# A change to a kernel

A Trainium2 kernel in raw Bass. Each change is traced through the code before it is run; then its result is given, and at the end why.

## The inputs

From the reference program:

~~~python
kernel_name = 'mk_xattn_ffn_d2_seqx_r8_fd53e4'
~~~

The reference program's inputs, by name, type and shape:

~~~text
x: float32 [4, 256, 256]
ctx_1024: float32 [4, 256, 128]
fside_BxSx2_0: float32 [4, 256, 2]
L0_xattn_in_proj_w: float32 [256, 128]
L0_xattn_conv_w: float32 [256, 1, 4]
L0_xattn_conv_b: float32 [256]
L0_xattn_x_proj_w: float32 [40, 256]
L0_xattn_dt_proj_w: float32 [256, 8]
L0_xattn_dt_proj_b: float32 [256]
L0_xattn_A_log: float32 [256, 16]
L0_xattn_D: float32 [256]
L0_ffn_w_gate: float32 [8, 256]
L0_ffn_w1: float32 [8, 704, 256]
L0_ffn_w2: float32 [8, 256, 704]
L0_ffn_w3: float32 [8, 704, 256]
L1_xattn_Wq: float32 [256, 256]
L1_xattn_Wkv: float32 [128, 512]
L1_xattn_Wout: float32 [256, 256]
L1_xattn_bout: float32 [256]
L1_ffn_ln_w: float32 [256]
L1_ffn_ln_b: float32 [256]
L1_ffn_W1: float32 [1024, 256]
L1_ffn_b1: float32 [1024]
L1_ffn_W2: float32 [256, 1024]
L1_ffn_b2: float32 [256]
~~~

## The kernel

This version passes the check below. Parts that the changes do not touch are left out, as marked.

~~~python
from contextlib import ExitStack
from functools import partial
import numpy as np
import concourse.bass as bass
from concourse import mybir
P = 128
B, L, H = 4, 256, 256
T = B * L
NT = T // P
CTX = 128
DI, NST, DTR, TAPS = 256, 16, 8, 4
ND = DI // P
PADL = L + TAPS - 1
# ... lines 14 to 17 left out
NHEAD, HD = 32, 8
HPU = 4
UNITS = B * NHEAD // HPU
HS = 32
# ... lines 22 to 28 left out
F32, BF16, F16 = mybir.dt.float32, mybir.dt.bfloat16, mybir.dt.float16
I32, U32 = mybir.dt.int32, mybir.dt.uint32
# ... lines 31 to 34 left out
LOG1P_SCALE = 0.0052326242
def _columns(*sizes):
    at, out = 0, {}
    for name, n in sizes:
        out[name] = (at, at + n)
        at += n
    return out, at
MIX, MIX_N = _columns(("in_proj", DI), ("x_proj", ND * (96 + DTR)), ("conv_w", ND * TAPS),
                      ("conv_b", ND), ("dt_b", ND), ("skip", ND), ("a_log", ND * NST))
CON, CON_N = _columns(("ident", P), ("lut", LUTN), ("lut_key", LUTN), ("expert_order", NT * E),
                      ("tile_index", SLOT_TILES + 1), ("ones", E), ("freq", NT * 8), ("rope_sign", NT * 8))
# ... lines 46 to 52 stand in the diff
def skewed(eng, count, stages, turn=2):
    late = max(s for s, _ in stages)
    first = late + late % 2 + turn
    loops = (count - first) // turn
    if loops < 2:
        loops = 0
    def peeled(r):
        for s, stage in stages:
            if 0 <= r - s < count:
                stage(r - s, (r - s) % turn)
    for r in range(first):
        peeled(r)
    if loops:
        with eng.Fori(0, loops) as v:
            for j in range(turn):
                for s, stage in stages:
                    stage(v * turn + (first + j - s), (first + j - s) % turn)
    for r in range(first + turn * loops, count + late):
        peeled(r)
# ... lines 72 to 76 left out
def build(nc, x, ctx_t, mix, dt_proj, route, w13, w2, late, ffn_w1, ffn_w2, con, con16, bc_select, ident_b, out,
# ... lines 78 to 80 left out
    with ExitStack() as ctx:
        def sb(name, shape, dt=F32):
            return ctx.enter_context(nc.sbuf_tensor(name, shape, dt))
        def sem(name):
            return ctx.enter_context(nc.semaphore(name))
        ps = ctx.enter_context(nc.psum_tensor("ps", [P, 8, 512], F32))
# ... lines 87 to 94 left out
        cons16 = sb("constants16", [P, 3 * P], F16)
# ... lines 96 to 114 left out
        w13h = weights[:, 0:E * W13E].bitcast(F16).rearrange("p (e m k n two) -> p e m k n two", e=E, m=2, k=2, two=2)
        chunks = weights[:, 0:E * W13E].rearrange("p (i n) -> p i n", n=SPLIT)
        chunks_h = weights[:, 0:E * W13E].bitcast(F16).rearrange("p (i n two) -> p i n two", n=SPLIT, two=2)
        NSPLIT = E * W13E // SPLIT
        w2s = weights[:, E * W13E:].rearrange("p (e j n) -> p e j n", e=E, j=KI)
        class Carve:
            def __init__(self, base, at=0):
                self.base, self.at = base, at
            def __call__(self, n, dt=F32):
                words = n if dt in (F32, I32, U32) else (n + 1) // 2
# ... lines 125 to 132 left out
        ident16, before16, ones16 = (cons16[:, i * P:(i + 1) * P] for i in range(3))
# ... lines 134 to 156 left out
        in_x, in_mix, in_misc, in_con, in_late, in_ffnw, out_done, zeroed = map(
            sem, ("in_x", "in_mix", "in_misc", "in_con", "in_late", "in_ffnw", "out_done", "zeroed"))
        in_w13, in_w13_next, in_w2, w_scaled, w_hi, w_lo_dve, w_lo_pool, w_placed, row_low = map(
            sem, ("in_w13", "in_w13_next", "in_w2", "w_scaled", "w_hi", "w_lo_dve", "w_lo_pool", "w_placed", "row_low"))
        in_ffn2 = sem("in_ffn2")
        ln_stats, ln_mv, ln_sd, ln_out, ln_chain = map(sem, ("ln_stats", "ln_mv", "ln_sd", "ln_out", "ln_chain"))
        dve_step, act_step = sem("dve_step"), sem("act_step")
        zero_pad, proj_mm, proj_copied, conv_done, u_done = map(
            sem, ("zero_pad", "proj_mm", "proj_copied", "conv_done", "u_done"))
        xproj_mm, bc_top, dtl_copied, dt_mm, sp_parts, bc_split, dt_ready, a_ready = map(
            sem, ("xproj_mm", "bc_top", "dtl_copied", "dt_mm", "sp_parts", "bc_split", "dt_ready", "a_ready"))
        b_mm, c_mm, c_copied, decay_done, drive_done, scan_done, prod_done, y_mm = map(
            sem, ("b_mm", "c_mm", "c_copied", "decay_done", "drive_done", "scan_done", "prod_done", "y_mm"))
        gate_done, gated, yt_mm, mixed = map(sem, ("gate_done", "gated", "yt_mm", "mixed"))
        xnt_mm, xnt_copied, logit_mm, picked, rank_mm, slots_ready, scattered = map(
            sem, ("xnt_mm", "xnt_copied", "logit_mm", "picked", "rank_mm", "slots_ready", "scattered"))
        wt_mm, wt_copied, wquant = map(sem, ("wt_mm", "wt_copied", "wquant"))
        row_in = [sem(f"row_in{i}") for i in range(2)]
        row_out = [sem(f"row_out{i}") for i in range(2)]
        row_mm, rowt_copied, up_mm, silu_done, h_done, ht_mm, ht_copied, down_mm, down_copied = map(
            sem, ("row_mm", "rowt_copied", "up_mm", "silu_done", "h_done", "ht_mm", "ht_copied", "down_mm",
                  "down_copied"))
        gathered = [sem(f"gathered{i}") for i in range(4)]
        combined = sem("combined")
        stack_zero, v_copied, roped, cast_hi, stacked, q_mm, rope_tab, sin_done = map(
            sem, ("stack_zero", "v_copied", "roped", "cast_hi", "stacked", "q_mm", "rope_tab", "sin_done"))
# ... lines 183 to 188 stand in the diff
            sem, ("bout_added", "bias_step", "bias_split", "f_rounded", "fy_done", "f2_rounded"))
        t1_mm, t1_copied, mx_mm, mx_done, t2_mm, t2_copied, s_mm, exp_done, v_unit = map(
            sem, ("t1_mm", "t1_copied", "mx_mm", "mx_done", "t2_mm", "t2_copied", "s_mm", "exp_done",
                  "v_unit"))
        pv_mm, o_copied, ot_mm, o_norm, at_mm, at_copied, wo_mm, attn_done = map(
            sem, ("pv_mm", "o_copied", "ot_mm", "o_norm", "at_mm", "at_copied", "wo_mm", "attn_done"))
        o_rec, fq_chain, f2_chain, hq_ready = map(
            sem, ("o_rec", "fq_chain", "f2_chain", "hq_ready"))
        hq_mm, hq_copied, f1_mm, gelu_done, fq_done, ft_mm, ft_copied, f2_mm, f2_done = map(
            sem, ("hq_mm", "hq_copied", "f1_mm", "gelu_done", "fq_done", "ft_mm", "ft_copied", "f2_mm",
                  "f2_done"))
# ... lines 200 to 202 left out
        mask16 = c(NT * E, F16)
# ... lines 204 to 212 left out
        xgt = [[c(2 * P, F16) for _ in range(2)] for _ in range(2)]
# ... lines 214 to 225 left out
        rounded = [c(SPLIT, F16) for _ in range(5)]
# ... lines 227 to 235 left out
        qst = c(UNITS * 2 * P, F16).rearrange("p (u t r) -> p u t r", u=UNITS, t=2)
        kst = c(UNITS * 2 * P, F16).rearrange("p (u t r) -> p u t r", u=UNITS, t=2)
        vst = c(UNITS * 2 * P).rearrange("p (u t r) -> p u t r", u=UNITS, t=2)
        rope_b = c(NT * H)
        orec = [c(4 * 2 * HPU) for _ in range(2)]
        rope_at = c.at
        rope_a = c(NT * H)
        xnt3 = c(2 * T).rearrange("p (k t) -> p k t", k=2)
        c = Carve(weights, rope_at)
        ost = c(UNITS * L).rearrange("p (u q) -> p u q", u=UNITS)
        bias_parts = c(F + H, BF16)
        bias_rem = c(F + H)
        thirty_second = c(P, BF16)
# ... lines 249 to 254 stand in the diff
        attnt = xnt3
        c = Carve(weights, late_end)
        xb = c(NT * H, BF16).rearrange("p (t h) -> p t h", t=NT)
        hn = c(NT * H)
        hb = c(NT * H, BF16)
        hqb = c(NT * H, BF16)
        hqt = c(2 * T, BF16).rearrange("p (k t) -> p k t", k=2)
        qs = [c(NT * H // BLK) for _ in range(4)]
        f1 = [c(F, BF16) for _ in range(2)]
        g1 = [c(F, BF16) for _ in range(2)]
        gy = [c(F, BF16) for _ in range(2)]
# ... lines 266 to 273 left out
        bank16 = [ps[:, b, :].bitcast(F16) for b in range(8)]
# ... lines 275 to 278 left out
        QD = 2
        def of_units(st, t):
            return st.rearrange("p (b g) t (j r) -> p b g t j r", b=B, r=HS)[:, t // 2, :, t % 2]
        @block.sync
        def _(sp):
# ... lines 284 to 292 left out
            if upto >= 2:
# ... lines 294 to 300 left out
                sp.dma_start(routed.rearrange("(i p) h -> p i h", p=P),
                             zrow[:].unsqueeze(1).broadcast_to([P, SLOT_TILES, H])).then_inc(zeroed, 16)
# ... lines 303 to 314 left out
                def load_rows(i, b):
                    need(sp, row_mm, i - 1)
                    sp.dma_start(xg[b], routed[bass.ds(i * P, P), :]).then_inc(row_in[b], 16)
                def store_rows(i, b):
                    sp.wait_ge(down_copied, i + 1)
                    sp.dma_start(expert_out[bass.ds(i * P, P), :], yrow[b]).then_inc(row_out[b], 16)
                skewed(sp, SLOT_TILES, [(0, load_rows), (3, store_rows)])
# ... lines 322 to 328 left out
            else:
                with sp.Fori(0, NT) as t:
                    sp.wait_ge(f2_done, t + 1)
                    sp.dma_start(out[bass.ds(t * P, P), :], xa[:, bass.ds(t, 1), :].rearrange("p a h -> p (a h)")) \
# ... lines 333 to 335 left out
        def _(pool):
# ... lines 337 to 346 left out
            for i in SPLIT_POOL:
                pool.wait_ge(w_hi, i + 1)
                nc.gpsimd.tensor_tensor(chunks_h[:, i, :, 1], chunks[:, i, :], rounded[i % 5], ALU.subtract) \
# ... lines 350 to 353 left out
            for t in range(NT):
                for s in range(2):
                    pool.indirect_dma_start(
                        routed, bass.IndirectOffsetOnAxis(ap=slots_i[:, s, t:t + 1].bitcast(U32), axis=0),
# ... lines 358 to 365 left out
            for t in range(NT):
                k = xn[:, t, :].rearrange("p (h r) -> p h r", r=HD)
                a = rope_s[:].rearrange("p (h r) -> p h r", r=HD)
                b = zrow[:].rearrange("p (h r) -> p h r", r=HD)
                cs = ang[:, 64 + t * 8:72 + t * 8].unsqueeze(1).broadcast_to([P, NHEAD, HD])
                sn = sin8[:, t * 8:t * 8 + 8].unsqueeze(1).broadcast_to([P, NHEAD, HD])
                rope_link(nc.gpsimd.tensor_tensor(a, k, cs, ALU.mult))
                rope_link(nc.gpsimd.tensor_tensor(b[:, :, 0::2], k[:, :, 1::2], sn[:, :, 0::2], ALU.mult))
                rope_link(nc.gpsimd.tensor_tensor(b[:, :, 1::2], k[:, :, 0::2], sn[:, :, 1::2], ALU.mult))
                ins = nc.gpsimd.tensor_tensor(k, a, b, ALU.add)
                ins.then_inc(k_roped, 1)
                pool.wait_ge(k_roped, t + 1)
            for b in range(2):
                pool.wait_ge(row_out[b], 16 * ((SLOT_TILES + 1 - b) // 2))
            pool.wait_ge(down_mm, SLOT_TILES)
            for t in range(NT):
                need(pool, combined, t - 3)
                for s in range(2):
                    pool.indirect_dma_start(
                        gat[t % 4][s], None, expert_out,
                        bass.IndirectOffsetOnAxis(ap=slots_i[:, s, t:t + 1].bitcast(U32), axis=0),
                        ).then_inc(gathered[t % 4], 16)
# ... lines 388 to 430 stand in the diff
            if upto < 4:
                return
            biases = late_s[:, LATE["b1"][0]:LATE["b2"][1]]
            pool.wait_ge(bout_added, 1)
            bias_chain = [0]
            def bias_link(ins):
                bias_chain[0] += 1
                ins.then_inc(bias_step, 1)
                pool.wait_ge(bias_step, bias_chain[0])
            bias_link(nc.gpsimd.tensor_copy(bias_parts[0:96, :], biases[0:96, :]))
            bias_link(nc.gpsimd.tensor_tensor(bias_rem[0:64, :], biases[0:64, :], bias_parts[0:64, :], ALU.subtract))
            bias_link(nc.gpsimd.tensor_copy(bias_parts[0:64, :], bias_rem[0:64, :]))
            bias_link(nc.gpsimd.tensor_tensor(bias_parts[0:32, :], bias_rem[0:32, :], bias_parts[0:32, :],
                                              ALU.subtract))
            nc.gpsimd.memset(thirty_second, 1.0 / 32).then_inc(bias_split, 1)
            def scale_f(t, b):
                pool.wait_ge(fy_done, t + 1)
                need(pool, ft_mm, t - 1)
                nc.gpsimd.tensor_tensor(gq[b].rearrange("p (n k) -> p n k", k=BLK),
                                        gy[b].rearrange("p (n k) -> p n k", k=BLK),
                                        fs[b][3].unsqueeze(2).broadcast_to([P, F // BLK, BLK]), ALU.mult) \
                  .then_inc(fq_done, 1)
            def finish(t, b):
                pool.wait_ge(f2_rounded, t + 1)
                nc.gpsimd.tensor_tensor(r4[b], f2[b], xb[:, t, :], ALU.add).then_inc(f2_chain, 1)
                pool.wait_ge(f2_chain, t + 1)
                nc.gpsimd.tensor_tensor(xa[:, t, :], xa[:, t, :], r4[b], ALU.add).then_inc(f2_done, 1)
            skewed(pool, NT, [(1, scale_f), (3, finish)])
        @block.tensor
        def _(pe):
            mm = nc.tensor.matmul
            pe.wait_ge(in_mix, 48)
            for d in range(ND):
                for h in range(2):
                    last = mm(ps[:, 2 * d + h, :], col(MIX, mixp, "in_proj", d * P, (d + 1) * P),
                              ctxt[:, h * 512:(h + 1) * 512], start=True, stop=True)
                last.then_inc(proj_mm, 1)
            for d in range(ND):
                pe.wait_ge(u_done, d + 1)
                for h in range(2):
                    uh = u[:, d, h * 512:(h + 1) * 512]
                    last = mm(ps[0:96 + DTR, 4 + h, :], col(MIX, mixp, "x_proj", d * (96 + DTR), (d + 1) * (96 + DTR)),
# ... lines 473 to 475 left out
            for d in range(ND):
                for h in range(2):
                    last = mm(ps[:, 2 * d + h, :], dtp[96:96 + DTR, d * P:(d + 1) * P],
# ... lines 479 to 484 left out
            def spread(k):
                n = k % NST
                need(pe, scan_done, k - 1)
                for h in range(2):
                    last = mm(driven(k)[:, h, :], sel[:, n * P:(n + 1) * P], bcst[:, h * 512:(h + 1) * 512],
# ... lines 490 to 492 left out
                for h in range(2):
                    last = mm(ps[:, 4 + h, :], sel[:, (NST + n) * P:(NST + n + 1) * P],
                              bcst[:, h * 512:(h + 1) * 512], start=True, stop=True)
                last.then_inc(c_mm, 1)
            def add_y(k):
# ... lines 498 to 501 left out
                for h in range(2):
                    last = mm(ps[:, 6 + h, :], ident, state[k % 4][:, h * 512:(h + 1) * 512],
# ... lines 504 to 507 left out
            for b in range(B):
                for h in range(2):
                    for d in range(ND):
                        last = nc.tensor.transpose(ps[:, b, h * H + d * P:h * H + (d + 1) * P],
                                                   mixed_y[d][:, b * L + h * P:b * L + (h + 1) * P], ident)
# ... lines 513 to 515 left out
            def transpose_normed(dst_banks, seen, halves=(0, 1)):
                for half in halves:
                    pe.wait_ge(ln_out, seen - (NT // 2 if half == 0 else 0))
                    for k in range(2):
                        for t in range(4):
                            last = nc.tensor.transpose(ps[:, dst_banks + 2 * k + half, t * P:(t + 1) * P],
                                                       xn[:, half * 4 + t, k * P:(k + 1) * P], ident)
# ... lines 523 to 525 left out
            for t in range(NT):
                pe.wait_ge(xnt_copied, 2 + t // 4 * 2)
                for k in range(2):
                    last = mm(ps[:, 0, t * E:(t + 1) * E], xnt[:, k, t * P:(t + 1) * P],
                              col(ROUTE, routep, "w_gate", k * E, (k + 1) * E),
                              start=(t == 0 and k == 0), stop=(t == NT - 1 and k == 1), skip_group_check=True)
            last.then_inc(logit_mm, 1)
            pe.wait_ge(picked, 1)
            mm(ps[:, 1, 0:NT * E], before16, mask16, start=True, stop=False, skip_group_check=True)
            for t in range(NT - 1):
                after = NT - 1 - t
                mm(ps[:, 1, (t + 1) * E:NT * E], ones16,
                   mask16[:, t * E:(t + 1) * E].unsqueeze(1).broadcast_to([P, after, E]),
                   start=False, stop=(t == NT - 2), skip_group_check=True)
            for t in range(NT):
                last = mm(ps[:, 2, 0:E], ones16, mask16[:, t * E:(t + 1) * E], start=(t == 0), stop=(t == NT - 1))
# ... lines 542 to 551 left out
            def project_ctx(g, bank, first, done):
                for t in range(2 * g, 2 * g + 2):
                    last = mm(ps[:, bank, (t % 2) * H:(t % 2 + 1) * H], ctxt[:, t * P:(t + 1) * P],
# ... lines 555 to 569 left out
            def expert_of(i):
                return pe.value_load(tile_expert[0:1, bass.ds(i, 1)], min_val=0, max_val=E - 1)
            def turn_rows(i, b):
                pe.wait_ge(row_in[b], (i // 2) * 16 + 16 if isinstance(i, int) else (i - b) * 8 + 16)
# ... lines 574 to 577 left out
            def up(i, b):
# ... lines 579 to 582 left out
                for m in range(2):
                    for k in range(2):
                        for n, (px, pw) in enumerate(parts):
                            for h in range(2):
                                last = mm(ps[:, 2 * m + h, 0:IC], xgt[b][px][:, k * P:(k + 1) * P],
                                          w13h[:, bass.ds(e, 1), m, k, h * IC:(h + 1) * IC, pw]
# ... lines 589 to 600 left out
            def down(i, b):
# ... lines 602 to 604 left out
                for j in range(KI):
                    w = min(P, I - j * P)
                    last = mm(ps[:, 7, 0:H], ht[b][0:w, j, :],
                              w2s[0:w, bass.ds(e, 1), j, :].rearrange("p a n -> p (a n)"),
                              start=(j == 0), stop=(j == KI - 1))
                last.then_inc(down_mm, 1)
            skewed(pe, SLOT_TILES, [(2, turn_h), (0, turn_rows), (1, up), (2, down)])
# ... lines 612 to 615 left out
            def project_q(g):
                pe.wait_ge(xnt_copied, 6 + g // 2 * 2)
                for t in range(2 * g, 2 * g + 2):
                    for k in range(2):
                        last = mm(ps[:, 4 + g, (t % 2) * H:(t % 2 + 1) * H], xnt3[:, k, t * P:(t + 1) * P],
# ... lines 621 to 627 left out
            pe.wait_ge(stacked, NT + QD)
            pe.wait_ge(q_raw, (NT - QD) // 2)
            pe.wait_ge(stack_ones, 1)
            def turn_qk(n, b):
                need(pe, t2_copied, n - 2)
                need(pe, t1_copied, n)
                for a, st in enumerate((qst, kst)):
                    for t in range(2):
                        last = mm(ps[:, 6, (2 * a + t) * P:(2 * a + t + 1) * P],
                                  st[:, bass.ds(n, 1), t, :].rearrange("p a r -> p (a r)"), ident16,
                                  start=(a + t == 0), stop=(a + t == 3), skip_group_check=True)
# ... lines 639 to 650 stand in the diff
                pe.wait_ge(t1_copied, n + 3 if not isinstance(n, int) else min(n + 3, UNITS))
                need(pe, t2_copied, n)
                for t in range(2):
                    last = mm(ps[:, 6, t * P:(t + 1) * P], qst[:, bass.ds(n, 1), t, :].rearrange("p a r -> p (a r)"),
                              ident16, start=(t == 0), stop=(t == 1), skip_group_check=True)
                last.then_inc(t2_mm, 1)
            def key_scores(n, b, heads):
# ... lines 658 to 673 stand in the diff
                need(pe, o_copied, n)
                for t in range(2):
                    for j in range(HPU):
                        last = mm(ps[j * HS:(j + 1) * HS, 7, 0:L], vu[b % 2][:, t, j * HS:(j + 1) * HS],
# ... lines 678 to 686 stand in the diff
            pe.wait_ge(mx_done, 2 * UNITS)
            def turn_o(g, k):
                need(pe, o_norm, 2 * g + k - 1)
                for w in range(4):
                    for t in range(2):
                        last = nc.tensor.transpose(ps[:, 2 * k + w // 2, (w % 2 * 2 + t) * P:(w % 2 * 2 + t + 1) * P],
                                                   ost[:, g * 8 + 4 * k + w, t * P:(t + 1) * P], ident)
                last.then_inc(ot_mm, 1)
            def turn_attn(g):
                pe.wait_ge(o_norm, 2 * g + 2)
                need(pe, at_copied, g - 1)
# ... lines 698 to 703 left out
            def project(g):
                pe.wait_ge(at_copied, g + 1)
                need(pe, attn_done, 2 * (g - 1))
                for t in range(2):
                    for k in range(2):
                        last = mm(ps[:, 6 + g % 2, t * H:(t + 1) * H], attnt[:, k, (2 * g + t) * P:(2 * g + t + 1) * P],
# ... lines 710 to 721 left out
            def turn_half(half):
                pe.wait_ge(hq_ready, half + 1)
                for k in range(2):
                    for t in range(4):
                        at = (4 * half + t) * H + k * P
                        last = nc.tensor.transpose(bankb[4 + 2 * half + k][:, t * P:(t + 1) * P], hqb[:, at:at + P],
                                                   identb[:])
                last.then_inc(hq_mm, 1)
            def bias(out, a, b):
                mm(out, thirty_second[0:96, :], bias_parts[0:96, a:b], start=True, stop=False)
# ... lines 732 to 735 left out
            def widen(t, b):
                if isinstance(t, int) and t == 2:
                    turn_half(1)
                if isinstance(t, int) and t == 4:
                    pe.wait_ge(hq_copied, 2)
                need(pe, f_rounded, t - 1)
                for h in range(2):
                    bias(ps[:, 2 * b + h, :], h * 512, (h + 1) * 512)
                    for k in range(2):
                        last = mm(ps[:, 2 * b + h, :], hqt[:, k, bass.ds(t * P, P)], w1q[:, k, h * 512:(h + 1) * 512],
                                  start=False, stop=(k == 1))
                last.then_inc(f1_mm, 1)
            def turn_f(t, b):
                pe.wait_ge(fq_done, t + 1)
                if isinstance(t, int) and t < 2:
# ... lines 751 to 756 left out
            def narrow(t, b):
# ... lines 758 to 760 left out
                for j in range(F // P):
                    last = mm(ps[:, 6 + b, 0:H], gqt[b][:, j, :], w2q[:, j, :], start=False, stop=(j == F // P - 1))
                last.then_inc(f2_mm, 1)
            skewed(pe, NT, [(0, widen), (3, narrow), (2, turn_f)])
        @block.scalar
        def _(act):
# ... lines 767 to 845 left out
            def copy_normed(dst, bank, seen, steps=range(4)):
                for i in steps:
                    half, k = i // 2, i % 2
                    act.wait_ge(xnt_mm, seen + i + 1)
                    A(dst[:, k, half * 512:(half + 1) * 512], ps[:, bank + 2 * k + half, :], ACT.Copy) \
# ... lines 851 to 858 left out
            for m, dst in enumerate((w1q, w2q)):
# ... lines 860 to 879 left out
            def copy_rows(i, b):
# ... lines 881 to 883 left out
                if isinstance(i, int) and i == 0:
# ... lines 885 to 898 left out
            skewed(act, SLOT_TILES, [(2, copy_ht), (0, copy_rows), (1, silus)])
            if upto < 3:
                return
            def cast_tile(st, src, second, t):
                dst = of_units(st, t)
                src = src.rearrange("p (g j r) -> p g j r", g=8, r=HD)
                A(dst[:, :, :, 0:8], src, ACT.Copy).then_inc(cast_hi, 1)
                A(dst[:, :, :, second:second + 8], src, ACT.Copy).then_inc(cast_hi, 1)
            act.wait_ge(down_mm, SLOT_TILES)
            A(vst.rearrange("p u t r -> p (u t) r"), ident.unsqueeze(1).broadcast_to([P, 2 * UNITS, P]), ACT.Copy,
# ... lines 909 to 913 left out
            def stack_v(first, last):
                for t in range(first, last):
                    A(of_units(vst, t)[:, :, :, 0:HD], vraw[:, t, :].rearrange("p (g j r) -> p g j r", g=8, r=HD),
                      ACT.Copy).then_inc(v_copied, 1)
            def save_q(g):
                act.wait_ge(q_mm, g + 1)
                A(rope_a[:, 2 * g * H:2 * (g + 1) * H], ps[:, 4 + g, :], ACT.Copy).then_inc(q_raw, 1)
# ... lines 921 to 923 left out
            for half in range(2):
                deviation(half * NT // 2, (half + 1) * NT // 2)
                copy_normed(xnt3, 0, 4, (2 * half, 2 * half + 1))
            act.wait_ge(stack_zero, 1)
            for t in range(QD):
                act.wait_ge(roped, t + 1)
                cast_tile(qst, rope_a[:, t * H:(t + 1) * H], 16, t)
# ... lines 931 to 935 left out
            def copy_q2(n, b):
                act.wait_ge(t2_mm, n + 1)
                need(act, s_mm, HPU * (n - 1))
                A(q2t[b % 2], ps[:, 6, 0:2 * P], ACT.Copy).then_inc(t2_copied, 1)
            def exps(n, b, heads):
                need(act, pv_mm, n - 1)
                for j in heads:
                    act.wait_ge(s_mm, HPU * n + (j + 1))
                    A(pexp[b % 2][:, 2 * j * L:2 * (j + 1) * L], ps[:, 4 + j % 2, :], ACT.Exp,
                      scale=float(1.0 / np.sqrt(HD))).then_inc(exp_done, 1)
            def copy_qk(n, b):
# ... lines 947 to 953 stand in the diff
            for g in range(B):
                act.wait_ge(at_mm, g + 1)
                A(attnt[:, :, g * L:(g + 1) * L], ps[:, 4 + g % 2, :].rearrange("p (k t) -> p k t", k=2), ACT.Copy) \
                    .then_inc(at_copied, 1)
            if upto < 4:
                return
            deviation(0, NT // 2)
            deviation(0, NT // 2)
            def copy_half(half):
                act.wait_ge(hq_mm, half + 1)
                for k in range(2):
                    last = A(hqt[:, k, half * 512:(half + 1) * 512], bankb[4 + 2 * half + k][:, 0:512], ACT.Copy)
# ... lines 966 to 973 left out
            def gelus(t, b):
# ... lines 975 to 977 left out
                if isinstance(t, int) and t == 1:
# ... lines 979 to 987 left out
            skewed(act, NT, [(0, round_f), (0, gelus), (2, copy_f), (3, round_f2)])
        @block.vector
        def _(dve):
# ... lines 991 to 1005 left out
            def ln_scale(tiles):
                dve.wait_ge(ln_sd, rounds[0])
                at = slice(tiles[0], tiles[-1] + 1)
                link(v.reciprocal(rs[:, at], sd[:, at]))
            def ln_apply(src, dst, tiles=range(NT), sums_too=False):
                ln_scale(tiles)
                for t in tiles:
                    outs[0] += 1
                    v.tensor_scalar(dst[:, t, :], src[:, t, :], mv[:, t, 0:1], rs[:, t:t + 1], ALU.subtract,
                                    ALU.mult).then_inc(ln_out, 1)
                if sums_too:
                    for i, t in enumerate(tiles):
                        dve.wait_ge(ln_out, outs[0] - len(tiles) + i + 1)
                        ln_sums(dst, t)
            def ln_apply_affine(src, between, dst, weight, bias, tiles):
                ln_scale(tiles)
                for t in tiles:
                    outs[0] += 1
                    v.scalar_tensor_tensor(out=between[:, t, :], in0=src[:, t, :], scalar=mv[:, t, 0:1],
                                           in1=weight, op0=ALU.subtract, op1=ALU.mult).then_inc(ln_out, 1)
                for i, t in enumerate(tiles):
                    dve.wait_ge(ln_out, outs[0] - len(tiles) + i + 1)
                    ins = v.scalar_tensor_tensor(out=dst[:, t, :], in0=between[:, t, :], scalar=rs[:, t:t + 1],
                                                 in1=bias, op0=ALU.mult, op1=ALU.add)
# ... lines 1030 to 1035 left out
            for d in range(ND):
# ... lines 1037 to 1039 left out
                link(v.tensor_scalar(acc, xpad[:, d, :, 0:L], w[0], None, ALU.mult))
                for k in range(1, TAPS - 1):
                    link(v.scalar_tensor_tensor(out=acc, in0=xpad[:, d, :, k:k + L], scalar=w[k], in1=acc,
                                                op0=ALU.mult, op1=ALU.add))
                v.scalar_tensor_tensor(out=acc, in0=xpad[:, d, :, TAPS - 1:], scalar=w[TAPS - 1], in1=acc,
                                       op0=ALU.mult, op1=ALU.add).then_inc(conv_done, 1)
# ... lines 1046 to 1049 left out
            link(v.tensor_tensor(rem[0:64, :], bc, bcst[0:64, :], ALU.subtract))
            link(v.tensor_copy(bcst[0:64, :], rem[0:64, :]))
            v.tensor_tensor(bcst[0:32, :], rem[0:32, :], bcst[0:32, :], ALU.subtract).then_inc(bc_split, 1)
            for d in range(ND):
                acc = sp_exp[:, d]
                for i, ((_, shift), sq) in enumerate(zip(LOG1P, sp_squares)):
                    dve.wait_ge(sp_squared, len(LOG1P) * d + (i + 1))
                    link(v.scalar_tensor_tensor(out=dts[:, d], in0=sq[:, d], scalar=shift, in1=acc, op0=ALU.add,
# ... lines 1058 to 1067 left out
            def scans(k):
# ... lines 1069 to 1071 left out
                v.tensor_tensor_scan(state[k % 4], decay[k % 4], driven(k).rearrange("p a n -> p (a n)"), 0.0,
                                     ALU.mult, ALU.add).then_inc(scan_done, 1)
# ... lines 1074 to 1082 left out
            def rests(chunk_numbers):
                for i in chunk_numbers:
                    dve.wait_ge(w_hi, i + 1)
                    v.scalar_tensor_tensor(out=chunks_h[:, i, :, 1], in0=chunks[:, i, :], scalar=WSCALE,
                                           in1=rounded[i % 5], op0=ALU.mult, op1=ALU.subtract).then_inc(w_lo_dve, 1)
# ... lines 1088 to 1145 left out
            link(v.scalar_tensor_tensor(out=key, in0=sh, scalar=float(E), in1=col(CON, cons, "expert_order"),
                                        op0=ALU.mult, op1=ALU.add))
            link(v.tensor_reduce(m_, v3(key), AX.X, ALU.max))
            link(v.tensor_tensor(v3(oh1), v3(key), over(m_), ALU.is_equal))
            link(v.scalar_tensor_tensor(out=key2, in0=oh1, scalar=-4096.0, in1=key, op0=ALU.mult, op1=ALU.add))
            link(v.tensor_reduce(m_, v3(key2), AX.X, ALU.max))
            link(v.tensor_tensor(v3(oh2), v3(key2), over(m_), ALU.is_equal))
            v.tensor_tensor(mask16, oh1, oh2, ALU.add).then_inc(picked, 1)
            link(v.tensor_tensor(tmp, oh2, sh, ALU.mult))
            link(v.tensor_reduce(k2_, v3(tmp), AX.X, ALU.add))
            lt = rt_lut.rearrange("p (t n) -> p t n", t=NT)
            link(v.tensor_tensor(lt, col(CON, cons, "lut_key").unsqueeze(1).broadcast_to([P, NT, LUTN]),
                                 k2_.unsqueeze(2).broadcast_to([P, NT, LUTN]), ALU.is_equal))
            link(v.tensor_tensor(lt, lt, col(CON, cons, "lut").unsqueeze(1).broadcast_to([P, NT, LUTN]), ALU.mult))
            link(v.tensor_reduce(ev, lt, AX.X, ALU.add))
            link(v.tensor_scalar(den, ev, 65536.0, None, ALU.add))
# ... lines 1162 to 1166 left out
            link(v.tensor_scalar(tiles, ps[:, 2, 0:E], 1.0 / P, (P - 1.0) / P - 0.5 + 0.5 / P, ALU.mult, ALU.add))
            link(v.tensor_scalar(tiles, tiles, MAGIC, -MAGIC, ALU.add, ALU.add))
            link(v.tensor_tensor_scan(upto_, col(CON, cons, "ones"), tiles, 0.0, ALU.mult, ALU.add))
            link(v.tensor_tensor(before, upto_, tiles, ALU.subtract))
            link(v.scalar_tensor_tensor(out=v3(pe_), in0=before.unsqueeze(1).broadcast_to([P, NT, E]),
                                        scalar=float(P), in1=v3(ps[:, 1, 0:NT * E]), op0=ALU.mult, op1=ALU.add))
            for s, oh in enumerate((oh1, oh2)):
                link(v.tensor_tensor(tmp, oh, pe_, ALU.mult))
                link(v.tensor_reduce(m_, v3(tmp), AX.X, ALU.add))
                link(v.tensor_copy(slots_i[:, s, :], m_))
            tx = texp.rearrange("p (i e) -> p i e", e=E)
            link(v.tensor_tensor(tx, col(CON, cons, "tile_index").unsqueeze(2).broadcast_to([P, SLOT_TILES + 1, E]),
                                 upto_.unsqueeze(1).broadcast_to([P, SLOT_TILES + 1, E]), ALU.is_ge))
            te = rt_lut[:, 0:SLOT_TILES + 1]
            link(v.tensor_reduce(te, tx, AX.X, ALU.add))
# ... lines 1182 to 1185 left out
            link(v.tensor_scalar(ang[:, 64:128], ang[:, 0:64], float(np.pi / 2), None, ALU.add))
            link(v.tensor_scalar(ang2[:], ang[:], float(1 / (2 * np.pi)), MAGIC, ALU.mult, ALU.add))
            link(v.tensor_scalar(ang2[:], ang2[:], -MAGIC, None, ALU.add))
            link(v.scalar_tensor_tensor(out=ang2[:], in0=ang2[:], scalar=float(-2 * np.pi), in1=ang[:], op0=ALU.mult,
                                        op1=ALU.add))
# ... lines 1191 to 1198 left out
            def rest_of_rows(i, b):
                dve.wait_ge(rowt_copied, i + 1)
                need(dve, up_mm, 2 * i - 2)
                v.tensor_tensor(xgt[b][1], ps[:, 6, 0:2 * P], xgt[b][0], ALU.subtract).then_inc(row_low, 1)
                if isinstance(i, int) and i == 0:
# ... lines 1204 to 1206 left out
            def copy_down(i, b):
                dve.wait_ge(down_mm, i + 1)
                need(dve, row_out[b], (i // 2) * 16 if isinstance(i, int) else (i - b) * 8)
                v.tensor_scalar(yrow[b], ps[:, 7, 0:H], 1.0 / WSCALE, None, ALU.mult).then_inc(down_copied, 1)
            skewed(dve, SLOT_TILES, [(0, rest_of_rows), (1, gate_h), (2, copy_down)])
            if upto >= 3:
                dve.wait_ge(down_mm, SLOT_TILES)
                link(v.memset(kst.rearrange("p u t r -> p (u t r)").bitcast(U32), 0))
                v.memset(kst.rearrange("p u t (j r) -> p (u t j) r", r=HS)[:, :, 24:25], -1.0).then_inc(stack_ones, 1)
            def low_halves(st, src, t, seen, low):
                dst = of_units(st, t)
                dve.wait_ge(cast_hi, seen)
                v.tensor_tensor(dst[:, :, :, low:low + 8], src.rearrange("p (g j r) -> p g j r", g=8, r=HD),
                                dst[:, :, :, 0:8], ALU.subtract).then_inc(stacked, 1)
            for t in range(NT):
                dve.wait_ge(gathered[t % 4], 32 * (t // 4 + 1))
                link(v.scalar_tensor_tensor(out=xa[:, t, :], in0=gat[t % 4][0], scalar=gate_w[:, 0, t:t + 1],
                                            in1=xa[:, t, :], op0=ALU.mult, op1=ALU.add))
                v.scalar_tensor_tensor(out=xa[:, t, :], in0=gat[t % 4][1], scalar=gate_w[:, 1, t:t + 1],
                                       in1=xa[:, t, :], op0=ALU.mult, op1=ALU.add).then_inc(combined, 1)
# ... lines 1227 to 1240 left out
            for t in range(QD + 1):
                if t < QD:
                    dve.wait_ge(q_mm, t // 2 + 1)
                    src = ps[:, 4 + t // 2, (t % 2) * H:(t % 2 + 1) * H].rearrange("p (h r) -> p h r", r=HD)
                    a = rope_a[:, t * H:(t + 1) * H].rearrange("p (h r) -> p h r", r=HD)
                    b = rope_b[:, t * H:(t + 1) * H].rearrange("p (h r) -> p h r", r=HD)
                    cs = ang[:, 64 + t * 8:72 + t * 8].unsqueeze(1).broadcast_to([P, NHEAD, HD])
                    sn = sin8[:, t * 8:t * 8 + 8].unsqueeze(1).broadcast_to([P, NHEAD, HD])
                    v.tensor_tensor(a, src, cs, ALU.mult)
                    v.tensor_tensor(b[:, :, 0::2], src[:, :, 1::2], sn[:, :, 0::2], ALU.mult)
                    link(v.tensor_tensor(b[:, :, 1::2], src[:, :, 0::2], sn[:, :, 1::2], ALU.mult))
                    v.tensor_tensor(a, a, b, ALU.add).then_inc(roped, 1)
                if t:
# ... lines 1254 to 1268 stand in the diff
                o = ps[:, 2 * k:2 * k + 2, :].rearrange("p a (u t j r) -> p (a u) t j r", t=2, u=2, r=HS)
                r = orec[k].rearrange("p (u t j) -> p u t j", t=2, j=HPU)
                for t in range(2):
                    v.reciprocal(r[:, :, t, :], o[:, :, t, :, HD]).then_inc(o_rec, 1)
                for t in range(2):
                    dve.wait_ge(o_rec, 2 * (2 * g + k) + t + 1)
                    last = v.tensor_tensor(
                        attn[:, t, g * 8 + 4 * k:g * 8 + 4 * k + 4, :].rearrange("p u (j r) -> p (u j) r", r=HD),
                        o[:, :, t, :, 0:HD], r[:, :, t, :].unsqueeze(3).broadcast_to([P, 4, HPU, HD]), ALU.mult)
                last.then_inc(o_norm, 1)
            for g in range(B):
# ... lines 1280 to 1282 left out
            def add_attn(t):
                dve.wait_ge(wo_mm, t // 2 + 1)
                v.tensor_tensor(xa[:, t, :], xa[:, t, :], ps[:, 6 + t // 2 % 2, (t % 2) * H:(t % 2 + 1) * H],
                                ALU.add).then_inc(attn_done, 1)
# ... lines 1287 to 1295 left out
            for half in range(2):
                tiles = range(half * NT // 2, (half + 1) * NT // 2)
                early = 2 if half else 0
# ... lines 1299 to 1304 left out
                if half == 0:
# ... lines 1306 to 1308 left out
                if half == 0:
# ... lines 1310 to 1312 left out
                cols = slice(half * NT // 2 * H, (half + 1) * NT // 2 * H)
                blks = slice(half * NT // 2 * H // BLK, (half + 1) * NT // 2 * H // BLK)
                mx_quant(hqb[:, cols], hb[:, cols], hn.bitcast(BF16)[:, cols], [q[:, blks] for q in qs],
                         NT // 2 * H // BLK).then_inc(hq_ready, 1)
            def quant_f(t, b):
# ... lines 1318 to 1324 left out
                def wide(a):
                    return a.unsqueeze(2).broadcast_to([P, F // BLK, BLK])
# ... lines 1327 to 1332 left out
                linked(v.tensor_scalar(inv.bitcast(I32), e2.bitcast(I32), -1.0, float(0x7F000000 + (6 << 23)),
                                       ALU.mult, ALU.add), 5)
                linked(v.tensor_tensor(blocks(gy[b]), blocks(g1[b]), wide(inv), ALU.mult), 6)
                linked(v.tensor_scalar(gy[b], gy[b], MAGIC, -MAGIC, ALU.add, ALU.add), 7)
                v.tensor_scalar(gy[b], gy[b], 127.0, None, ALU.min).then_inc(fy_done, 1)
            skewed(dve, NT, [(1, quant_f)])
def kernel(x, ctx_1024, fside_BxSx2_0, L0_xattn_in_proj_w, L0_xattn_conv_w, L0_xattn_conv_b, L0_xattn_x_proj_w,
# ... lines 1340 to 1345 left out
    def rows(a, n):
        a = np.asarray(a)
        return a.reshape(n, P, -1).transpose(1, 0, 2).reshape(P, -1)
    def every(a):
        return np.broadcast_to(np.asarray(a).reshape(1, -1), (P, np.asarray(a).size))
# ... lines 1351 to 1362 left out
    before = np.triu(np.ones((P, P)), 1)
# ... lines 1364 to 1369 left out
    select = np.broadcast_to((k % 32 == j) & (k < 96), (P, 32, P)).reshape(P, 32 * P)
    given = {
        "x": np.asarray(x).reshape(T, H),
        "ctx_t": np.asarray(ctx_1024).reshape(T, CTX).T,
        "mix": np.concatenate([np.asarray(L0_xattn_in_proj_w).T, rows(bc, ND),
# ... lines 1375 to 1399 left out
~~~

## The check

Each version is built for the chip and then run in the instruction-level simulator with its race detector on. The run must end, and the outputs must be finite and agree with the reference within bounds. A version can fail by a data race, a semaphore race, a deadlock, NaN or inf, wrong values, a read of memory that it has not written, or a refusal by the build. The simulator fills memory that was never written with NaN and refuses most reads of bytes that still belong to an earlier tile.

## Change 1, to the kernel above

~~~diff
--- before.py
+++ after.py
@@ -46,7 +46,6 @@
 LATE, LATE_N = _columns(("wq", 2 * H), ("wout", 2 * H), ("bout", H), ("ln_w", H), ("ln_b", H),
                         ("b1", F), ("b2", H))
 ROUTE, ROUTE_N = _columns(("w_gate", 2 * E), ("pos", NT * 8), ("wkv", 2 * H))
-FILLED = 3
 def need(eng, sem, value):
     if not isinstance(value, int) or value > 0:
         eng.wait_ge(sem, value)
@@ -183,6 +182,7 @@
         k_mm, v_mm, k_saved, v_saved, k_roped, rope_step, sin_signed, stack_ones = map(
             sem, ("k_mm", "v_mm", "k_saved", "v_saved", "k_roped", "rope_step", "sin_signed", "stack_ones"))
         q_raw, pq_step, stacked_late, vst_zero = map(sem, ("q_raw", "pq_step", "stacked_late", "vst_zero"))
+        masked = sem("masked")
         y_saved = sem("y_saved")
         sp_exped, sp_squared = sem("sp_exped"), sem("sp_squared")
         bout_added, bias_step, bias_split, f_rounded, fy_done, f2_rounded = map(
@@ -249,6 +249,7 @@
         c = Carve(work)
         qkt = [c(4 * P, F16) for _ in range(4)]
         q2t = [c(2 * P, F16) for _ in range(2)]
+        kmask = [c(HPU * L, F16).rearrange("p (j k) -> p j k", j=HPU) for _ in range(4)]
         pexp = [c(HPU * 2 * L) for _ in range(2)]
         vu = [c(2 * P).rearrange("p (t r) -> p t r", t=2) for _ in range(2)]
         attn = rope_b.rearrange("p (t u r) -> p t u r", t=2, u=UNITS)
@@ -388,43 +389,62 @@
             if upto < 3:
                 return
             nc.gpsimd.memset(qst.rearrange("p u t r -> p (u t r)").bitcast(U32), 0).then_inc(stack_zero, 1)
+            for b in range(4):
+                nc.gpsimd.memset(kmask[b].rearrange("p j k -> p (j k)").bitcast(U32), 0).then_inc(stack_zero, 1)
             pool.wait_ge(vst_zero, 1)
             nc.gpsimd.memset(vst.rearrange("p u t (j r) -> p (u t j) r", r=HS)[:, :, 8:9], 1.0) \
               .then_inc(stack_zero, 1)
-            pool.wait_ge(stack_zero, 2)
-            def stack_q(t):
-                pool.wait_ge(q_raw, (t - QD) // 2 + 1)
+            pool.wait_ge(stack_zero, 6)
+            def stack_q(t, part):
                 q = rope_a[:, t * H:(t + 1) * H].rearrange("p (h r) -> p h r", r=HD)
                 a = rope_s[:].rearrange("p (h r) -> p h r", r=HD)
                 b = rope_b[:, t * H:(t + 1) * H].rearrange("p (h r) -> p h r", r=HD)
                 cs = ang[:, 64 + t * 8:72 + t * 8].unsqueeze(1).broadcast_to([P, NHEAD, HD])
                 sn = sin8[:, t * 8:t * 8 + 8].unsqueeze(1).broadcast_to([P, NHEAD, HD])
-                nc.gpsimd.tensor_tensor(a, q, cs, ALU.mult).then_inc(pq_step, 1)
-                nc.gpsimd.tensor_tensor(b[:, :, 0::2], q[:, :, 1::2], sn[:, :, 0::2], ALU.mult).then_inc(pq_step, 1)
-                nc.gpsimd.tensor_tensor(b[:, :, 1::2], q[:, :, 0::2], sn[:, :, 1::2], ALU.mult).then_inc(pq_step, 1)
-                pool.wait_ge(pq_step, 6 * (t - QD) + 3)
-                nc.gpsimd.tensor_tensor(q, a, b, ALU.add).then_inc(pq_step, 1)
-                pool.wait_ge(pq_step, 6 * (t - QD) + 4)
                 dst = of_units(qst, t)
-                q = rope_a[:, t * H:(t + 1) * H].rearrange("p (g j r) -> p g j r", g=8, r=HD)
-                nc.gpsimd.tensor_copy(dst[:, :, :, 0:8], q).then_inc(pq_step, 1)
-                nc.gpsimd.tensor_copy(dst[:, :, :, 16:24], q).then_inc(pq_step, 1)
-                pool.wait_ge(pq_step, 6 * (t - QD) + 6)
-                nc.gpsimd.tensor_tensor(dst[:, :, :, 8:16], q, dst[:, :, :, 0:8], ALU.subtract) \
-                  .then_inc(stacked_late, 1)
+                qg = rope_a[:, t * H:(t + 1) * H].rearrange("p (g j r) -> p g j r", g=8, r=HD)
+                if part == 0:
+                    pool.wait_ge(q_raw, (t - QD) // 2 + 1)
+                    nc.gpsimd.tensor_tensor(a, q, cs, ALU.mult).then_inc(pq_step, 1)
+                    nc.gpsimd.tensor_tensor(b[:, :, 0::2], q[:, :, 1::2], sn[:, :, 0::2], ALU.mult).then_inc(pq_step, 1)
+                elif part == 1:
+                    nc.gpsimd.tensor_tensor(b[:, :, 1::2], q[:, :, 0::2], sn[:, :, 1::2], ALU.mult).then_inc(pq_step, 1)
+                    pool.wait_ge(pq_step, 6 * (t - QD) + 3)
+                    nc.gpsimd.tensor_tensor(q, a, b, ALU.add).then_inc(pq_step, 1)
+                    pool.wait_ge(pq_step, 6 * (t - QD) + 4)
+                elif part == 2:
+                    nc.gpsimd.tensor_copy(dst[:, :, :, 0:8], qg).then_inc(pq_step, 1)
+                    nc.gpsimd.tensor_copy(dst[:, :, :, 16:24], qg).then_inc(pq_step, 1)
+                    pool.wait_ge(pq_step, 6 * (t - QD) + 6)
+                else:
+                    nc.gpsimd.tensor_tensor(dst[:, :, :, 8:16], qg, dst[:, :, :, 0:8], ALU.subtract) \
+                      .then_inc(stacked_late, 1)
             for t in range(QD, NT - 3):
-                stack_q(t)
+                for part in range(4):
+                    stack_q(t, part)
             pool.wait_ge(stacked_late, NT - 3 - QD)
             pool.wait_ge(v_copied, NT)
+            def mask_k(n, b):
+                pool.wait_ge(t1_copied, n + 1)
+                for j in range(HPU):
+                    need(pool, s_mm, HPU * (n - 4) + (j + 1) if n >= 4 else 0)
+                    r = slice(j * HS, (j + 1) * HS)
+                    nc.gpsimd.tensor_copy(kmask[b][r, j, :], qkt[b][r, 2 * P:4 * P]).then_inc(masked, 1)
+                    pool.wait_ge(masked, HPU * n + j + 1)
             def copy_v(n, b):
                 need(pool, pv_mm, n - 1)
                 nc.gpsimd.tensor_copy(vu[b % 2], vst[:, bass.ds(n, 1)].rearrange("p a t r -> p (a t) r")) \
                   .then_inc(v_unit, 1)
-                if isinstance(n, int) and n in (1, 3, 5):
-                    t = NT - 3 + n // 2
-                    stack_q(t)
-                    pool.wait_ge(stacked_late, t + 1 - QD)
-            skewed(pool, UNITS, [(0, copy_v)], turn=6)
+            def late_q(n):
+                t = NT - 3 + n // 4
+                if t < NT:
+                    stack_q(t, n % 4)
+                    if n % 4 == 3:
+                        pool.wait_ge(stacked_late, t + 1 - QD)
+            for n in range(UNITS):
+                mask_k(n, n % 4)
+                copy_v(n, n % 4)
+                late_q(n)
             pool.wait_ge(ln_out, 3 * NT)
             nc.gpsimd.tensor_tensor(xa[:], xa[:], col(LATE, late_s, "bout").unsqueeze(1).broadcast_to([P, NT, H]),
                                     ALU.add).then_inc(bout_added, 1)
@@ -639,12 +659,12 @@
                 last.then_inc(t1_mm, 1)
             def row_scores(n, b, half):
                 pe.wait_ge(t1_copied, n + 1)
+                pe.wait_ge(masked, HPU * n + 2 * half + 2)
                 need(pe, mx_done, 2 * n + half - 1)
                 for t in range(2):
-                    for j in (2 * half, 2 * half + 1):
-                        r = slice(j * HS, (j + 1) * HS)
-                        last = mm(ps[:, j, t * L:(t + 1) * L], qkt[b][r, t * P:(t + 1) * P], qkt[b][r, 2 * P:4 * P],
-                                  start=(t == 0), stop=(t == 1), skip_group_check=True)
+                    last = mm(ps[:, 2 * half + t, :], qkt[b][:, t * P:(t + 1) * P],
+                              kmask[b][:, 2 * half:2 * half + 2, :].rearrange("p j k -> p (j k)"),
+                              start=True, stop=True)
                 last.then_inc(mx_mm, 1)
             def turn_q(n, b):
                 pe.wait_ge(mx_done, 2 * n + 2)
@@ -658,16 +678,10 @@
                 pe.wait_ge(t2_copied, n + 1)
                 for j in heads:
                     need(pe, exp_done, HPU * n + (j - 1))
-                    r = slice(j * HS, (j + 1) * HS)
                     for t in range(2):
-                        last = mm(ps[:, 4 + j % 2, t * L:(t + 1) * L], qkt[b][r, (2 + t) * P:(3 + t) * P],
-                                  q2t[b % 2][r, :], start=(t == 0), stop=(t == 1), skip_group_check=True)
+                        last = mm(ps[:, 4 + j % 2, t * L:(t + 1) * L], kmask[b][:, j, t * P:(t + 1) * P],
+                                  q2t[b % 2], start=(t == 0), stop=(t == 1), skip_group_check=True)
                     last.then_inc(s_mm, 1)
-            def fill_array(n, b):
-                if isinstance(n, int) and n < FILLED:
-                    for _ in range(3):
-                        mm(ps[:, 7, :], ident16, ident16.unsqueeze(1).broadcast_to([P, 4, P]), start=True, stop=True,
-                           skip_group_check=True)
             def weigh_v(n, b):
                 pe.wait_ge(exp_done, HPU * n + HPU)
                 pe.wait_ge(v_unit, n + 1)
@@ -678,9 +692,9 @@
                                   pexp[b % 2][:, (j * 2 + t) * L:(j * 2 + t + 1) * L], start=(t == 0), stop=(t == 1),
                                   skip_group_check=True)
                 last.then_inc(pv_mm, 1)
-            skewed(pe, UNITS, [(0, fill_array), (3, turn_q), (1, partial(row_scores, half=0)),
-                               (4, partial(key_scores, heads=(2,))), (1, fill_array), (1, partial(row_scores, half=1)),
-                               (4, partial(key_scores, heads=(3,))), (0, turn_qk), (2, fill_array),
+            skewed(pe, UNITS, [(3, turn_q), (1, partial(row_scores, half=0)),
+                               (4, partial(key_scores, heads=(2,))), (1, partial(row_scores, half=1)),
+                               (4, partial(key_scores, heads=(3,))), (0, turn_qk),
                                (3, partial(key_scores, heads=(0,))), (5, weigh_v),
                                (3, partial(key_scores, heads=(1,)))], turn=4)
             pe.wait_ge(o_copied, UNITS)
@@ -947,7 +961,7 @@
                 act.wait_ge(t1_mm, n + 1)
                 if not isinstance(n, int) or n > 3:
                     act.wait_ge(mx_mm, 2 * (n - 3))
-                    act.wait_ge(s_mm, HPU * (n - 3))
+                    act.wait_ge(masked, HPU * (n - 3))
                 A(qkt[b], ps[:, 6, :], ACT.Copy).then_inc(t1_copied, 1)
             skewed(act, UNITS, [(4, partial(exps, heads=(0, 1))), (3, copy_q2), (4, partial(exps, heads=(2, 3))),
                                 (0, copy_qk)], turn=4)
@@ -1254,15 +1268,15 @@
                     low_halves(qst, rope_a[:, (t - 1) * H:t * H], t - 1, 2 * NT + 2 * t, 8)
             def maxima(n, b, half):
                 dve.wait_ge(mx_mm, 2 * n + (half + 1))
-                rows = qst[:, bass.ds(n, 1)].rearrange("p a t (j r) -> p j (a t) r", r=HS)
-                v.tensor_reduce(rows[:, 2 * half:2 * half + 2, :, 24],
-                                ps[:, 2 * half:2 * half + 2, :].rearrange("p j (t k) -> p j t k", t=2),
+                rows = qst[:, bass.ds(n, 1)].rearrange("p a t (j r) -> p (a t) j r", r=HS)
+                v.tensor_reduce(rows[:, :, 2 * half:2 * half + 2, 24],
+                                ps[:, 2 * half:2 * half + 2, :].rearrange("p t (j k) -> p t j k", j=2),
                                 AX.X, ALU.max).then_inc(mx_done, 1)
             def copy_o(n, b):
                 dve.wait_ge(pv_mm, n + 1)
                 v.tensor_copy(ost[:, bass.ds(n, 1), :].rearrange("p a q -> p (a q)"), ps[:, 7, 0:L]) \
                     .then_inc(o_copied, 1)
-            dve.wait_ge(stack_zero, 1)
+            dve.wait_ge(stack_zero, 5)
             skewed(dve, UNITS, [(6, copy_o), (1, partial(maxima, half=0)), (1, partial(maxima, half=1))], turn=4)
             def norm_o(g, k):
                 dve.wait_ge(ot_mm, 2 * g + k + 1)
~~~

### Trace

1. The hunks, in order.
 - `FILLED = 3` goes.
 - A semaphore `masked` is added.
 - `kmask`: four F16 tiles of [P, 4, 256] in `work`, placed between `q2t` and `pexp`.
 - Pool: four `kmask` memsets increment `stack_zero`, and the wait on it goes from 2 to 6. `stack_q` is split into four parts. `mask_k` is added. The skewed loop over `copy_v` becomes an unrolled loop `mask_k(n)`, `copy_v(n)`, `late_q(n)`.
 - PE: `row_scores` waits on `masked` and uses K = 128 matmuls into banks 2*half + t. `key_scores` reads `kmask`. `fill_array` goes from the definitions and the stage list.
 - Activation: `copy_qk` waits on `masked` instead of `s_mm`.
 - Vector: `maxima` has new views over the same banks, and its `stack_zero` wait goes from 1 to 5.

2. Space and placement. Each `kmask` takes 512 words, so 8 KiB in all. The tiles after `Carve(work)` sum to 4*256 + 2*128 + 4*512 + 2*2048 + 2*256 = 7936 words, or 31744 bytes. The size of `work` is left out, so the limit cannot be formed. The memsets also run right after the last gathers are issued. Whether anything still read by Vector, such as `gat`, lies under words 1280 to 3327 of `work` depends on left-out lines. This stays open.

3. `stack_zero` counts. The `qst` memset brings 1, the four `kmask` memsets bring 5, the `vst` memset brings 6. Pool waits 6, Vector waits 5, Activation keeps `act.wait_ge(stack_zero, 1)`, which the first increment (`qst`) meets. The increments come from one engine in queue order, so the counts name the intended writes.

4. `row_scores` algebra. `qkt[b][:, t*P:(t+1)*P]` is [128, 128]. The moving operand is [128, 512], covering two heads of 256 keys. The output is one full bank of 512 fp32, the legal maximum. Head j's block is nonzero only on rows 32j to 32j+31, since `mask_k` writes `kmask[b][r, j, :]` and the memset zeroes the rest. The product is therefore the per-head score. Bank 2*half + t holds (j, k).
 `maxima` reads it as `p t (j k) -> p t j k`, giving [P, 2, 2], and writes `rows[:, :, 2*half:2*half+2, 24]`, also [P, t, j]. The indices agree.

5. `key_scores`: the stationary operand `kmask[b][:, j, t*P:(t+1)*P]` is 128 by 128 and `q2t[b % 2]` is [128, 256]. Zero rows remove the other heads. Values match the old contraction over `r`.

6. Do the bank waits still hold? Unit n, half h writes banks 2h and 2h+1 and waits `mx_done` >= 2n + h - 1, which is the maxima of (n-1, h). The banks per half are the same pair as before. The line `need(pe, mx_done, 2 * n + half - 1)` closes it.

7. Reuse of `qkt[b]`: readers of unit n-4 are the row scores (`mx_mm` >= 2(n-3)) and `mask_k` (`masked` >= 4(n-3)). `key_scores` no longer reads it. Both readers are covered.

8. Reuse of `kmask[b]`: for n >= 4, head j, Pool waits `s_mm` >= 4(n-4) + j + 1. PE issues heads 2 and 3 of unit r-4 before heads 0 and 1 of r-3, so `s_mm` counts in order 4u + j + 1. The Trainium skill's TensorE page says matmuls start and complete in program order, so this also covers the earlier `row_scores` reads. Closed.

9. Can the new Pool order keep up with PE? Pool's program is now `mask_k(0)`, `copy_v(0)`, `late_q(0)`, `mask_k(1)`, `copy_v(1)`, and so on. `copy_v` keeps `need(pool, pv_mm, n - 1)`.
 - n = 0: value -1, no wait. `masked` was 4.
 - n = 1: value 0, no wait. `masked` was 8.
 - n = 2: `mask_k(2)` needs `t1_copied` >= 3 and brings `masked` to 12. `copy_v(2)` then waits `pv_mm` >= 1.
 - `mask_k(3)` comes after that wait in Pool's stream.

10. PE rounds. Late is 5 and turn is 4, so `first` = 5 + 1 + 4 = 10, and rounds 0 to 9 are peeled.
 - Round 0: `turn_qk(0)`.
 - Round 1: `row_scores(0)` waits `masked` >= 2 then 4; `turn_qk(1)`.
 - Round 2: `row_scores(1)` waits 6 then 8; `turn_qk(2)`.
 - Round 3: `turn_q(0)`; `row_scores(2)` waits 10 then 12, met by `mask_k(2)`; `turn_qk(3)`; `key_scores(0)` heads 0 and 1. `weigh_v` has index -2.
 - Round 4: `turn_q(1)`, then `row_scores(3, half=0)` waits `masked` >= 4*3 + 0 + 2 = 14.
 `weigh_v(0)` is at stage 5, so it is issued in round 5.

11. Is there any way for `pv_mm` to reach 1 before round 5? Its increment is `last.then_inc(pv_mm, 1)` at the end of `weigh_v`, and unit 0 of that stage runs only when r - 5 = 0. PE stands in round 4 at 14 with `masked` at 12. Pool stands in `copy_v(2)` at `pv_mm` >= 1 with `pv_mm` at 0. The increments of `masked` are only in `mask_k`, on the same Pool stream. Neither side can advance on any schedule.

12. General form: `row_scores(n+1)` in round n+2 needs `mask_k(n+1)`, which follows `copy_v(n)`, which needs `weigh_v(n-2)` in round n+3. The cycle first closes at n = 2. The old Pool loop could lag because `v_unit` was only needed at stage 5; now `masked` is needed at stage 1 behind the same wait.

13. Remaining places. `late_q` covers t = 5, 6, 7 over n = 0 to 11, parts 0 to 3, and the step counts 6(t-2)+3, +4, +6 stay consistent. The `fill_array` removal takes no wait with it: it wrote bank 7 without increments.

14. Weighing. The algebra, bank reuse and buffer reuse hold. The early `kmask` memset and the size of `work` remain open through left-out lines. The certain fault is the Pool and PE cycle at unit 3, so the forecast is a hang in the attention loop.

Verdict before the run: it deadlocks (chance of passing: 3 in 100).

### Result

The version deadlocked.

~~~text
DeadlockException: Deadlock detected!
simulate(): machine quiescent with 22 timeline(s) still parked — deadlock:
  core 0 I-3061: parked on SemWait { wait: SyncWait { sync_type: semaphore, id: 198, ant_name: Some("masked"), wait_mode: sem_ge_imm, wait_value: Some(14), wait_reg: None }, receive_overhead_ns: 12 }
  core 0 I-4943: parked on SemWait { wait: SyncWait { sync_type: semaphore, id: 214, ant_name: Some("s_mm"), wait_mode: sem_ge_imm, wait_value: Some(3), wait_reg: None }, receive_overhead_ns: 8 }
  core 0 I-562: parked on SemWait { wait: SyncWait { sync_type: semaphore, id: 217, ant_name: Some("pv_mm"), wait_mode: sem_ge_imm, wait_value: Some(1), wait_reg: None }, receive_overhead_ns: 35 }
  core 0 I-5990: parked on SemWait { wait: SyncWait { sync_type: semaphore, id: 210, ant_name: Some("mx_mm"), wait_mode: sem_ge_imm, wait_value: Some(7), wait_reg: None }, receive_overhead_ns: 7 }
[cut]
~~~

## Trying a fix

Steps 10 and 11 found this: PE is the wait `masked` >= 14 in `row_scores(3)`, Pool the wait `pv_mm` >= 1 in `copy_v(2)`. Activation's `s_mm` >= 3 and Vector's `mx_mm` >= 7 follow from PE. The message is cut. Masks must run ahead of copies.

~~~diff
--- before.py
+++ after.py
@@ -442,8 +442,10 @@
                     if n % 4 == 3:
                         pool.wait_ge(stacked_late, t + 1 - QD)
-            for n in range(UNITS):
-                mask_k(n, n % 4)
-                copy_v(n, n % 4)
-                late_q(n)
+            for n in range(UNITS + 4):
+                if n < UNITS:
+                    mask_k(n, n % 4)
+                    late_q(n)
+                if n >= 4:
+                    copy_v(n - 4, n % 4)
             pool.wait_ge(ln_out, 3 * NT)
             nc.gpsimd.tensor_tensor(xa[:], xa[:], col(LATE, late_s, "bout").unsqueeze(1).broadcast_to([P, NT, H]),
~~~

`copy_v(n-4)` needs `weigh_v(n-6)` in round n-1, whose masks end at unit n-2; `mask_k(n)` needs at most `copy_v(n-6)`. No cycle remains. `ost` unit 7 overlays `rope_a` tile 7, which `late_q(11)` still reads; the old order let `copy_o(7)` overtake it. Now `late_q(11)` precedes `copy_v(7)`, and `late_q(7)` precedes `copy_v(6)`. The early `kmask` memsets over unseen users of `work` remain the main risk, so passing is likely but not sure. Chance of passing: 70 in 100.

The patched version passed the check.

The run confirms that the deadlock is gone and that nothing behind it fails the check; the patched version was not run on a chip. The patch cures the fault and keeps the whole change; it only issues each `vu` copy and its `v_unit` later. The overlap of `ost` with `rope_a` was read from the code, and no run showed it. The moved `late_q` call was not tested alone. The doubt about the `kmask` memsets rested on left-out lines.

## Why change 1 failed

Each engine's stream in the code runs in order, so a wait for a later round must not stand ahead of work that an earlier round needs. In the starting kernel the `copy_v` lag was harmless, because stage 1 needed nothing from Pool behind it.

A second rule concerns the overlay: `copy_o(u)` may write `ost` only after Pool's last read of the `rope_a` tile under it. The starting kernel finished tile 7 at n = 5, before `copy_v(7)`. The change moved that last read to `late_q(11)`.

A chip would hang too, since the waits are real semaphore waits in the program; not run.

The trace in hindsight. The forecast of a hang was right, and steps 9 to 11 decided it. Step 12's general form also recounts correctly. Step 13 checked the tiles and step counts of `late_q` but not the reuse of `rope_a` by `ost`, which the later last read puts at risk. Step 2 left two doubts that rested on left-out lines, the size of `work` and the early `kmask` memsets over words 1280 to 3327. The patched version keeps that layout and those memsets and passes the same check, so the check raises neither; for the memsets, that pass proves nothing about a chip. The same pass supports the view in steps 4 to 8 that values and buffer reuse hold in the simulator.

To carry over. When a new product is added to an engine's stream that already makes a late-stage product, take the software-pipeline stage at which the consumer needs each one, and check that no wait for a later round stands ahead of the product needed in an earlier round. When a read is moved later, check also what overwrites its bytes.
